# A change to a kernel

A Trainium2 kernel in Tile for eight cores. Each change is traced through the code before it is run; then its result is given, and at the end why.

## The inputs

From the reference program:

~~~python
kernel_name = 'mk_rec_standalone_d1_rec_r8_704400'
_drawn_inputs = setup_float32
def setup_float32(seed: int=0):
    np.random.seed(seed)
    _w = jnp.asarray
    def _rec_inputs():
        import jax
        import jax.numpy as jnp
        _rk = jax.random.key(0)
        r_inputs = -0.00103678 + 1.00048 * jax.random.normal(jax.random.fold_in(_rk, 1), (512, 40, 16), jnp.float32)
        return r_inputs
    r_inputs = _rec_inputs()
    def _L0_rec_setup():
        import jax, jax.numpy as jnp
        import numpy as np
        B, M, D = (256, 40, 16)
        UNITS = [100, 100, 100]
        W_SCALE = 0.05
        key = jax.random.key(0)
        ks = jax.random.split(key, 6)
        inputs = jax.random.normal(ks[0], (B, M, D), dtype=jnp.float32)
        W0 = jax.random.normal(ks[1], (M, M, UNITS[0]), dtype=jnp.float32) * W_SCALE
        W1 = jax.random.normal(ks[2], (M, UNITS[0], UNITS[1]), dtype=jnp.float32) * W_SCALE
        W2 = jax.random.normal(ks[3], (M, UNITS[1], UNITS[2]), dtype=jnp.float32) * W_SCALE
        b0 = jnp.zeros((UNITS[0],), dtype=jnp.float32)
        b1 = jnp.zeros((UNITS[1],), dtype=jnp.float32)
        b2 = jnp.zeros((UNITS[2],), dtype=jnp.float32)
        lin_w = jax.random.normal(ks[4], (sum(UNITS), 1), dtype=jnp.float32) * W_SCALE
        lin_b = jnp.zeros((1,), dtype=jnp.float32)
        return {'inputs': inputs, 'W0': W0, 'W1': W1, 'W2': W2, 'b0': b0, 'b1': b1, 'b2': b2, 'lin_w': lin_w, 'lin_b': lin_b}
    _L0_rec_all = _L0_rec_setup()
    _L0_rec_in = {k: v for k, v in _L0_rec_all.items() if k in ('W0', 'W1', 'W2', 'b0', 'b1', 'b2', 'lin_w', 'lin_b')}
    del _L0_rec_all
    return {'r_inputs': r_inputs, 'L0_rec_W0': _L0_rec_in['W0'], 'L0_rec_W1': _L0_rec_in['W1'], 'L0_rec_W2': _L0_rec_in['W2'], 'L0_rec_b0': _L0_rec_in['b0'], 'L0_rec_b1': _L0_rec_in['b1'], 'L0_rec_b2': _L0_rec_in['b2'], 'L0_rec_lin_w': _L0_rec_in['lin_w'], 'L0_rec_lin_b': _L0_rec_in['lin_b']}
def setup_float32(seed=0):
    import zlib
    import numpy as np
    out = dict(_drawn_inputs(seed))
    spreads = {'L0_rec_b0': (0.0, 0.1), 'L0_rec_b1': (0.0, 0.292), 'L0_rec_b2': (0.0, 0.294)}
    factors = {}
    for name, (base, spread) in spreads.items():
        noise = np.random.default_rng([zlib.crc32(name.encode()), seed]).standard_normal(out[name].shape)
        drawn = base * np.exp(spread * noise) if base else spread * noise
        out[name] = jnp.asarray(drawn.astype(out[name].dtype))
    for name, factor in factors.items():
        out[name] = (out[name] * factor).astype(out[name].dtype)
    return out
def setup_inputs():
    return {k: jnp.asarray(v).astype(jnp.bfloat16) for k, v in setup_float32(0).items()}
~~~

## The kernel

This version passes the check below.

~~~python
import numpy as np
import concourse.bass as bass
import concourse.tile as tile
from concourse import mybir
BF16 = mybir.dt.bfloat16
F32 = mybir.dt.float32
MULT = mybir.AluOpType.mult
ADD = mybir.AluOpType.add
COPY = mybir.ActivationFunctionType.Copy
ENG = mybir.EngineType
M = 40
D = 16
H = 100
JP = 16
JL = 13
NC = 8
BK = 5
CH = 8
GR = 24
ROWS = BK * GR
KD = 60
WIN = M + 1
NT = 1024
NG = NC * JL
LC = BK
XROW = 128 - ROWS
KG = [128 if c < LC else ROWS + (c == LC) for c in range(CH)]
KC = [ROWS + (c == LC) for c in range(CH)]
C_ID, C_SEL = KD, KD + H
SPREAD = 4
C_REP = C_SEL + SPREAD * 128
C_END = C_REP + 128
COPIED = (5, 6, 7, 4)
TWO_ONES = 1.0019378662109375
QC, KC0 = 320, 324
NSEL = M + 1
def input_shard_spec():
    every = ("core_a", "core_b", "hbm")
    return {"r_inputs": (every, None, None), "L0_rec_W2": (every, None, None)}
def _const_table():
    t = np.zeros((H, C_END), np.float32)
    for p in range(H):
        for m in range(KD):
            t[p, m] = float(m % M == p % M)
    for k in range(BK):
        for i in range(GR):
            t[(CH * k + i) % M, C_REP + k * GR + i] = 0.5 if i < CH else 1.0
            for c in range(SPREAD):
                t[CH * k + c, C_SEL + c * 128 + k * GR + i] = 1.0
    for i in range(XROW):
        t[M, C_REP + ROWS + i] = 1.0
        for c in range(SPREAD):
            t[LC * i + c, C_SEL + c * 128 + ROWS + i] = 1.0
    t[:H, C_ID:C_SEL] = np.eye(H)
    return t
def _fold_table():
    f = np.zeros((128, 8), np.float32)
    for p in range(128):
        f[p, p // D] = 1.0
    return f
def kernel(tc, ins, outs):
    nc = tc.nc
    x, w0, w1, w2 = ins["r_inputs"], ins["L0_rec_W0"], ins["L0_rec_W1"], ins["L0_rec_W2"]
    b0, b1, b2 = ins["L0_rec_b0"], ins["L0_rec_b1"], ins["L0_rec_b2"]
    lw, lb = ins["L0_rec_lin_w"], ins["L0_rec_lin_b"]
    out = outs[0]
    const_d = nc.inline_tensor(_const_table().astype(mybir.dt.np(BF16)), name="const_c")
    fold_d = nc.inline_tensor(_fold_table(), name="fold_c")
    with tc.sbuf_pool(name="sb", bufs=1) as sb, tc.psum_pool(name="ps", bufs=1) as ps:
        def bank(name):
            return ps.tile([128, 512], F32, name=name, tag="A", bufs=4)
        def pair(name):
            return ps.tile([128, NT], F32, name=name, tag="B", bufs=2)
        vT = sb.tile([M, H], BF16, name="vT")
        row = sb.tile([1, 64], BF16, name="row")
        rows = sb.tile([1, NC, 64], BF16, name="rows")
        w2t = sb.tile([H, 5, H], BF16, name="w2t")
        l2b = sb.tile([H, H], BF16, name="l2b")
        con = sb.tile([128, C_END], BF16, name="con")
        w1t = sb.tile([M, JL, H], BF16, name="w1t")
        xt = sb.tile([128, NT], BF16, name="xt")
        xp = sb.tile([128, NT], BF16, name="xp")
        P = sb.tile([128, CH, NT], BF16, name="P")
        wall = sb.tile([128, NC, H], BF16, name="wall")
        w0n = sb.tile([M, 5, H], BF16, name="w0n")
        w0t = sb.tile([M, 5, H], BF16, name="w0t")
        s0 = sb.tile([M, 5, H], BF16, name="s0")
        gall = sb.tile([128, NC, CH, JP], BF16, name="gall")
        slin = sb.tile([M, JP], BF16, name="slin")
        s2 = sb.tile([KD, WIN, JP], BF16, name="s2")
        v2 = sb.tile([H, 1 + KD], BF16, name="v2")
        cs = sb.tile([128, 8, NG], F32, name="cs")
        R = sb.tile([128, 8], F32, name="R")
        vec = sb.tile([H, 2], BF16, name="vec")
        bt = sb.tile([H, 2], BF16, name="bt")
        lbt = sb.tile([1, 1], BF16, name="lbt")
        fold = sb.tile([128, 8], F32, name="fold")
        with tc.collective(
            replica_groups=[list(range(NC))],
            shared_outs=[vT[:], wall[0:ROWS], gall[0:ROWS], gall[ROWS:128, :, 0:LC, :], rows[:]], sems=4,
        ) as cc, tc.manual_schedule(engines={ENG.PE, ENG.DVE, ENG.Activation, ENG.Pool, ENG.SP}):
            sem_v, sem_w, sem_g, sem_o = cc.sems
            dummy = sb.tile([128, 512], BF16, name="dummy")
            warm = sb.tile([1, 1], F32, name="warm")
            nc.vector.memset(dummy[:], 0.0)
            nc.vector.memset(xt[:, 0:512].bitcast(F32), TWO_ONES)
            nc.vector.memset(con[:, C_SEL:C_END], 0.0)
            nc.vector.memset(xt[:, 512:NT].bitcast(F32), TWO_ONES)
            xv = x[:, :, :].rearrange("b i d -> i b d")
            def load_x(h, eng):
                eng.dma_start(
                    out=xt[0:M, h * 512:(h + 1) * 512].rearrange("i (b d) -> i b d", d=D),
                    in_=xv[:, h * 32:(h + 1) * 32, :],
                )
            nc.sync.dma_start(out=w2t[:], in_=w2[:, :, :].rearrange("k h l -> h k l"))
            nc.sync.dma_start(out=l2b[:], in_=lw[200:300, :].rearrange("l o -> o l").to_broadcast([H, H]))
            load_x(0, nc.scalar)
            nc.scalar.activation(out=warm[:], in_=dummy[0:1, 0:1], func=COPY)
            pid = nc.sync.partition_id()
            j0 = (13 * pid - 4 * ((pid + 1) >> 3)).with_bounds(min_val=0, max_val=H - JL)
            nc.sync.dma_start(
                out=w0n[:], in_=w0[:, :, :].rearrange("(k r) a j -> r a k j", r=CH)[pid, :, :, :]
            )
            nc.sync.dma_start(
                out=w0t[:], in_=w0[:, :, :].rearrange("a (k r) j -> a r k j", r=CH)[:, pid, :, :]
            )
            nc.sync.dma_start(out=w1t[:], in_=w1[:, bass.ds(j0, JL), :])
            nc.sync.dma_start(out=fold[:], in_=fold_d[:, :])
            nc.sync.dma_start(out=lbt[:], in_=lb[:].unsqueeze(1))
            nc.sync.dma_start(out=bt[:, 0:1], in_=b1[:].unsqueeze(1))
            nc.scalar.dma_start(out=con[0:NSEL, C_SEL:C_END], in_=const_d[0:NSEL, C_SEL:C_END])
            load_x(1, nc.scalar)
            nc.gpsimd.dma_start(out=con[0:H, 0:C_SEL], in_=const_d[:, 0:C_SEL])
            nc.gpsimd.dma_start(out=vec[:], in_=lw[100:300, :].rearrange("(t h) o -> h (t o)", t=2))
            nc.gpsimd.dma_start(out=wall[ROWS:ROWS + 1, LC, :], in_=b0[:].unsqueeze(0))
            nc.gpsimd.dma_start(
                out=gall[ROWS:ROWS + 1, 0:7, LC, 0:JL], in_=lw[0:7 * JL, :].rearrange("(r j) o -> o r j", j=JL)
            )
            nc.gpsimd.dma_start(out=gall[ROWS:ROWS + 1, 7, LC, 0:JL], in_=lw[H - JL:H, :].rearrange("j o -> o j"))
            nc.gpsimd.dma_start(out=bt[:, 1:2], in_=b2[:].unsqueeze(1))
            copied = {}
            for c in COPIED:
                bs = sb.tile([ROWS, NT], BF16, name="bs", tag="bs", bufs=CH)
                nc.sync.dma_start(out=bs[:], in_=xt[c:M:CH, :].unsqueeze(1).to_broadcast([BK, GR, NT]))
                copied[c] = bs
                if c == COPIED[0]:
                    for k in COPIED:
                        if k < LC:
                            nc.sync.dma_start(out=P[ROWS:128, k, :], in_=xt[k:M:LC, :])
            nc.vector.memset(P[96:128, LC, :].bitcast(F32), TWO_ONES)
            nc.vector.memset(s2[:], 0.0)
            nc.vector.memset(slin[:], 0.0)
            nc.vector.memset(cs[:, :, 7 * JL:7 * JL + 1], 1.0)
            nc.vector.memset(cs[:, :, 7 * JL + 1:7 * JL + 4], 0.0)
            def fill(n):
                wp = bank("wp")
                for _ in range(n):
                    nc.tensor.matmul(wp[:], lhsT=dummy[:, 0:128], rhs=dummy[:], start=True, stop=True)
            fill(7)
            v5 = sb.tile([H, 5], BF16, name="v5")
            with nc.allow_low_precision("V feeds a bf16 matmul"):
                for k in range(5):
                    junk = sb.tile([H, H], BF16, name="vjunk", tag="vjunk", bufs=2)
                    nc.vector.scalar_tensor_tensor(
                        out=junk[:], in0=w2t[:, k, :], scalar=1.0, in1=l2b[:], op0=MULT, op1=MULT,
                        accum_out=v5[:, k:k + 1],
                    )
            wid = con[0:M, 0:KD]
            pieces = dict(copied)
            def spread_half(c, h, dst, lo=C_SEL):
                nc.tensor.matmul(
                    dst, lhsT=con[:, lo + c * 128:lo + (c + 1) * 128], rhs=xt[:, h * 512:(h + 1) * 512],
                    start=True, stop=True,
                )
            def replicate(h):
                xr = bank("xr")
                spread_half(0, h, xr[:], lo=C_REP)
                return xr
            def keep(h, xr):
                nc.scalar.activation(out=xp[:, h * 512:(h + 1) * 512], in_=xr[:], func=COPY)
            def spread(c):
                bp = pair("bp")
                for h in range(2):
                    spread_half(c, h, bp[:, h * 512:(h + 1) * 512])
                pieces[c] = bp
            def evac(c):
                bs = sb.tile([128, NT], BF16, name="bs", tag="bs", bufs=CH)
                nc.scalar.activation(out=bs[:], in_=pieces[c][:], func=COPY)
                pieces[c] = bs
            def mult(c, eng=nc.vector):
                n = pieces[c].shape[0]
                eng.tensor_tensor(out=P[0:n, c, :], in0=pieces[c][:], in1=xp[0:n, :], op=MULT)
            def mult_half(c, h, src, eng=nc.vector):
                n = slice(h * 512, (h + 1) * 512)
                q = src.shape[0]
                eng.tensor_tensor(out=P[0:q, c, n], in0=src, in1=xp[0:q, n], op=MULT)
            w1T = sb.tile([H, JL, KD], BF16, name="w1T")
            def turn_w1(j, n):
                w1p = bank("w1p")
                for o in range(n):
                    nc.tensor.matmul(w1p[0:H, o * KD:(o + 1) * KD], lhsT=w1t[:, j + o, :], rhs=wid, start=True, stop=True)
                dst = w1T[:, j:j + n, :].rearrange("h j k -> h (j k)")
                return dst, w1p[0:H, 0:n * KD]
            keep(0, replicate(0))
            vp = bank("vp")
            nc.tensor.matmul(vp[0:5, 0:H], lhsT=v5[:], rhs=con[0:H, C_ID:C_SEL], start=True, stop=True)
            v5T = sb.tile([5, H], BF16, name="v5T")
            nc.vector.tensor_copy(out=v5T[:], in_=vp[0:5, 0:H])
            inc = cc.remote_dma_broadcast_einops(vT[:], v5T[:], remote_sem=sem_v, repeat="R k h -> S (R k) h")
            zero = bank("zero")
            spread_half(0, 0, zero[:])
            xr1 = replicate(1)
            keep(1, xr1)
            zero_h1 = pair("bp")
            spread_half(0, 1, zero_h1[:, 0:512])
            zero1 = sb.tile([128, 512], BF16, name="zero1")
            nc.scalar.activation(out=zero1[:], in_=zero_h1[:, 0:512], func=COPY)
            one = bank("one")
            spread_half(1, 0, one[:])
            dst, w1p = turn_w1(0, 7)
            nc.scalar.activation(out=dst, in_=w1p, func=COPY)
            w1_rest = turn_w1(7, 6)
            nc.vector.tensor_tensor(out=s0[:], in0=w0n[:], in1=w0t[:], op=ADD)
            inc_w = 0
            for k in range(BK):
                for i, n in ((0, min(GR, M - CH * k)), (M - CH * k, GR - M + CH * k)):
                    if n > 0:
                        a, p = (CH * k + i) % M, GR * k + i
                        inc_w += cc.remote_dma_broadcast_einops(
                            wall[p:p + n], s0[a:a + n, k, :], remote_sem=sem_w, repeat="R a j -> S a R j"
                        )
            nc.vector.tensor_copy(out=v2[:, 0:1], in_=vec[:, 0:1])
            mult_half(0, 0, zero[:])
            mult_half(1, 0, one[:])
            cc.wait_inc(sem_v, inc, acquire=[vT[:]])
            v2p = bank("v2p")
            nc.tensor.matmul(v2p[0:H, 0:KD], lhsT=vT[:], rhs=wid, start=True, stop=True)
            nc.vector.tensor_copy(out=v2[:, 1:1 + KD], in_=v2p[0:H, 0:KD])
            nc.vector.tensor_copy(out=w1_rest[0], in_=w1_rest[1])
            mult_half(0, 1, zero1[:], nc.gpsimd)
            spread(2)
            evac(2)
            one = bank("one")
            spread_half(1, 1, one[:])
            mult_half(1, 1, one[:])
            for bk, (j, n) in enumerate(((0, 7), (7, 6))):
                sp = bank("sp")
                spv = sp[0:KD, 0:n * WIN].rearrange("a (j k) -> a j k", k=WIN)
                for o in range(n):
                    nc.tensor.matmul(
                        spv[:, o, :], lhsT=w1T[:, j + o, :], rhs=v2[:, 0:WIN],
                        start=(o == 0), stop=False, skip_group_check=True,
                    )
                nc.tensor.matmul(
                    spv[:, :, 1:WIN], lhsT=v2[:, 1:1 + KD], rhs=w1T[:, j:j + n, 0:M],
                    start=False, stop=True, skip_group_check=True,
                )
                dst = s2[:, :, j:j + n].rearrange("a k j -> a j k")
                if bk == 0:
                    nc.vector.tensor_copy(out=dst, in_=spv)
                else:
                    for o, lhsT, rhs in (
                        (QC, v2[:, 1:1 + KD], bt[:, 0:1]), (KC0, vec[:, 0:1], bt[:, 0:1]), (KC0, vec[:, 1:2], bt[:, 1:2]),
                    ):
                        nc.tensor.matmul(
                            sp[0:lhsT.shape[1], o:o + 1], lhsT=lhsT, rhs=rhs,
                            start=False, stop=True, skip_group_check=True,
                        )
                    nc.scalar.activation(out=dst, in_=spv, func=COPY)
            spread(3)
            evac(3)
            mult(2)
            mult(6)
            nc.vector.tensor_copy(out=slin[:, 0:JL], in_=s2[0:M, 0, 0:JL])
            nc.vector.tensor_copy(out=slin[:, JL:JL + 1], in_=sp[0:M, QC:QC + 1])
            k0 = sb.tile([1, 1], F32, name="k0")
            nc.vector.scalar_tensor_tensor(
                out=k0[:], in0=sp[0:1, KC0:KC0 + 1], scalar=float(D), in1=lbt[:], op0=MULT, op1=ADD
            )
            mult(5, nc.gpsimd)
            inc_g = 0
            for k in range(BK):
                inc_g += cc.remote_dma_broadcast_einops(
                    gall[GR * k:GR * k + GR].rearrange("a r c j -> a r (c j)"),
                    s2[CH * k:CH * k + GR, 1 + CH * k:1 + CH * k + CH, :].rearrange("a c j -> a (c j)"),
                    remote_sem=sem_g, repeat="R a f -> S a R f",
                )
            inc_g += cc.remote_dma_broadcast_einops(
                gall[ROWS:128, :, 0:LC, :], slin[:].rearrange_multi_partition("(i c) j -> i c j", c=LC),
                remote_sem=sem_g, repeat="R i c j -> S i R c j",
            )
            accC = []
            def layer1(c, first=False, last=False):
                for t in range(8):
                    nc.tensor.matmul(
                        accC[t // 4][:, (t % 4) * H:(t % 4 + 1) * H], lhsT=P[0:KC[c], c, t * 128:(t + 1) * 128],
                        rhs=wall[0:KC[c], c, :], start=(first and t % 4 == 0), stop=last, skip_group_check=True,
                    )
            mult(3)
            mult_half(7, 0, pieces[7][:, 0:512])
            mult_half(7, 1, pieces[7][:, 512:NT], nc.gpsimd)
            cc.wait_inc(sem_w, inc_w, acquire=[wall[0:ROWS]])
            accC += [bank("accC"), bank("accC")]
            layer1(0, first=True)
            layer1(1)
            layer1(2)
            layer1(6)
            for h in range(2):
                mult_half(4, h, pieces[4][:, h * 512:(h + 1) * 512])
            cc.wait_inc(sem_g, inc_g, acquire=[gall[0:ROWS], gall[ROWS:128, :, 0:LC, :]])
            nc.vector.tensor_copy(out=gall[:, 7, 0:LC, 0], in_=gall[:, 7, 0:LC, JL])
            nc.vector.memset(gall[:, 7, LC:CH, 0:1], 0.0)
            layer1(5)
            layer1(3)
            layer1(7)
            layer1(4, last=True)
            for bk in range(2):
                av = accC[bk][:, 0:4 * H].rearrange("p (t j) -> p t j", j=H)
                nc.scalar.activation(out=cs[:, bk * 4:bk * 4 + 4, 0:7 * JL], in_=av[:, :, 0:7 * JL], func=COPY)
                nc.scalar.activation(out=cs[:, bk * 4:bk * 4 + 4, 7 * JL + 4:NG], in_=av[:, :, 7 * JL:H], func=COPY)
            for t in range(8):
                acc = pair("accG") if t < 2 else bank("accG")
                for c in range(CH):
                    nc.tensor.matmul(
                        acc[:, 0:NG], lhsT=P[0:KG[c], c, t * 128:(t + 1) * 128], rhs=gall[0:KG[c], :, c, 0:JL],
                        start=(c == 0), stop=(c == CH - 1),
                    )
                junk = sb.tile([128, NG], F32, name="junk", tag="junk", bufs=2)
                nc.vector.scalar_tensor_tensor(
                    out=junk[:], in0=acc[:, 0:NG], scalar=1.0, in1=cs[:, t, :],
                    op0=MULT, op1=MULT, accum_out=R[:, t:t + 1],
                )
            fin = pair("fin")
            for t in range(8):
                nc.tensor.matmul(fin[0:1, t * 8:(t + 1) * 8], lhsT=R[:, t:t + 1], rhs=fold[:], start=True, stop=True)
            nc.vector.tensor_scalar_add(out=row[:], in0=fin[0:1, 0:64], scalar1=k0[:])
            inc = cc.remote_dma_broadcast_einops(rows[:], row[:], remote_sem=sem_o, repeat="R p f -> S p R f")
            cc.wait_inc(sem_o, inc, acquire=[rows[:]])
        nc.sync.dma_start(out=out[:, :].rearrange("n o -> o n"), in_=rows[:].rearrange("p r f -> p (r f)"))
~~~

## The check

Each version is built for the chip and then run in the instruction-level simulator with its race detector on. The run must end, and the outputs must be finite and agree with the reference within bounds. A version can fail by a data race, a semaphore race, a deadlock, NaN or inf, wrong values, a read of memory that it has not written, or a refusal by the build. The simulator fills memory that was never written with NaN and refuses most reads of bytes that still belong to an earlier tile. Tile gives a tile its slot at its first write; tiles of one tag take their slots in the order in which the code first writes them, while other ready work may be reordered; a deadlock over slots is found when the kernel is built. The race detector takes semaphore waits and drains, with what follows from them, as order. Queue order serves between TensorE's matmuls and transposes, except in the row-tile case below; on another engine it does not order a compute instruction's write after an earlier compute instruction's read, whatever the distance. It also counts as data races, when nothing orders them, two engines on one PSUM bank and 32-partition quadrant, reads included; two matmuls from different row tiles of one tiling mode into one bank and quadrant; and two Pool instructions in which different Q7 cores both read or both write the same 16 partitions, the cores being counted from each operand's start partition. A wait on an engine's compute instruction covers its earlier compute instructions. Most reads of SBUF or PSUM bytes last written under another tensor's name are refused, padding included.

## Change 1, to the kernel above

~~~diff
--- before.py
+++ after.py
@@ -71,7 +71,7 @@
             return ps.tile([128, 512], F32, name=name, tag="A", bufs=4)
         def pair(name):
             return ps.tile([128, NT], F32, name=name, tag="B", bufs=2)
-        vT = sb.tile([M, H], BF16, name="vT")
+        v2 = sb.tile([H, 1 + KD], BF16, name="v2")
         row = sb.tile([1, 64], BF16, name="row")
         rows = sb.tile([1, NC, 64], BF16, name="rows")
         w2t = sb.tile([H, 5, H], BF16, name="w2t")
@@ -88,7 +88,6 @@
         gall = sb.tile([128, NC, CH, JP], BF16, name="gall")
         slin = sb.tile([M, JP], BF16, name="slin")
         s2 = sb.tile([KD, WIN, JP], BF16, name="s2")
-        v2 = sb.tile([H, 1 + KD], BF16, name="v2")
         cs = sb.tile([128, 8, NG], F32, name="cs")
         R = sb.tile([128, 8], F32, name="R")
         vec = sb.tile([H, 2], BF16, name="vec")
@@ -97,14 +96,14 @@
         fold = sb.tile([128, 8], F32, name="fold")
         with tc.collective(
             replica_groups=[list(range(NC))],
-            shared_outs=[vT[:], wall[0:ROWS], gall[0:ROWS], gall[ROWS:128, :, 0:LC, :], rows[:]], sems=4,
+            shared_outs=[v2[:, 1:1 + M], wall[0:ROWS], gall[0:ROWS], gall[ROWS:128, :, 0:LC, :], rows[:]], sems=4,
         ) as cc, tc.manual_schedule(engines={ENG.PE, ENG.DVE, ENG.Activation, ENG.Pool, ENG.SP}):
             sem_v, sem_w, sem_g, sem_o = cc.sems
             dummy = sb.tile([128, 512], BF16, name="dummy")
             warm = sb.tile([1, 1], F32, name="warm")
-            nc.vector.memset(dummy[:], 0.0)
+            nc.vector.memset(con[:, C_SEL:C_END].bitcast(F32), 0.0)
             nc.vector.memset(xt[:, 0:512].bitcast(F32), TWO_ONES)
-            nc.vector.memset(con[:, C_SEL:C_END], 0.0)
+            nc.vector.memset(dummy[:].bitcast(F32), 0.0)
             nc.vector.memset(xt[:, 512:NT].bitcast(F32), TWO_ONES)
             xv = x[:, :, :].rearrange("b i d -> i b d")
             def load_x(h, eng):
@@ -114,6 +113,7 @@
                 )
             nc.sync.dma_start(out=w2t[:], in_=w2[:, :, :].rearrange("k h l -> h k l"))
             nc.sync.dma_start(out=l2b[:], in_=lw[200:300, :].rearrange("l o -> o l").to_broadcast([H, H]))
+            nc.scalar.dma_start(out=con[0:NSEL, C_SEL:C_END], in_=const_d[0:NSEL, C_SEL:C_END])
             load_x(0, nc.scalar)
             nc.scalar.activation(out=warm[:], in_=dummy[0:1, 0:1], func=COPY)
             pid = nc.sync.partition_id()
@@ -128,7 +128,6 @@
             nc.sync.dma_start(out=fold[:], in_=fold_d[:, :])
             nc.sync.dma_start(out=lbt[:], in_=lb[:].unsqueeze(1))
             nc.sync.dma_start(out=bt[:, 0:1], in_=b1[:].unsqueeze(1))
-            nc.scalar.dma_start(out=con[0:NSEL, C_SEL:C_END], in_=const_d[0:NSEL, C_SEL:C_END])
             load_x(1, nc.scalar)
             nc.gpsimd.dma_start(out=con[0:H, 0:C_SEL], in_=const_d[:, 0:C_SEL])
             nc.gpsimd.dma_start(out=vec[:], in_=lw[100:300, :].rearrange("(t h) o -> h (t o)", t=2))
@@ -166,6 +165,7 @@
                         accum_out=v5[:, k:k + 1],
                     )
             wid = con[0:M, 0:KD]
+            inc = cc.remote_dma_broadcast_einops(v2[:, 1:1 + M], v5[:], remote_sem=sem_v, repeat="R h k -> S h (R k)")
             pieces = dict(copied)
             def spread_half(c, h, dst, lo=C_SEL):
                 nc.tensor.matmul(
@@ -202,11 +202,6 @@
                 dst = w1T[:, j:j + n, :].rearrange("h j k -> h (j k)")
                 return dst, w1p[0:H, 0:n * KD]
             keep(0, replicate(0))
-            vp = bank("vp")
-            nc.tensor.matmul(vp[0:5, 0:H], lhsT=v5[:], rhs=con[0:H, C_ID:C_SEL], start=True, stop=True)
-            v5T = sb.tile([5, H], BF16, name="v5T")
-            nc.vector.tensor_copy(out=v5T[:], in_=vp[0:5, 0:H])
-            inc = cc.remote_dma_broadcast_einops(vT[:], v5T[:], remote_sem=sem_v, repeat="R k h -> S (R k) h")
             zero = bank("zero")
             spread_half(0, 0, zero[:])
             xr1 = replicate(1)
@@ -232,10 +227,8 @@
             nc.vector.tensor_copy(out=v2[:, 0:1], in_=vec[:, 0:1])
             mult_half(0, 0, zero[:])
             mult_half(1, 0, one[:])
-            cc.wait_inc(sem_v, inc, acquire=[vT[:]])
-            v2p = bank("v2p")
-            nc.tensor.matmul(v2p[0:H, 0:KD], lhsT=vT[:], rhs=wid, start=True, stop=True)
-            nc.vector.tensor_copy(out=v2[:, 1:1 + KD], in_=v2p[0:H, 0:KD])
+            cc.wait_inc(sem_v, inc, acquire=[v2[:, 1:1 + M]])
+            nc.vector.tensor_copy(out=v2[:, 1 + M:1 + KD], in_=v2[:, 1:1 + KD - M])
             nc.vector.tensor_copy(out=w1_rest[0], in_=w1_rest[1])
             mult_half(0, 1, zero1[:], nc.gpsimd)
             spread(2)
~~~

### Trace

1. The diff in order.
 - `v2` [100, 61] bf16 is declared where `vT` [40, 100] stood. `vT` is gone.
 - `shared_outs` lists `v2[:, 1:1 + M]`, columns 1 to 40, in place of `vT[:]`.
 - DVE memsets: `con[:, C_SEL:C_END].bitcast(F32)` first, then the first half of `xt`, then `dummy[:].bitcast(F32)`, then the second half of `xt`.
 - The ACT-queue DMA into `con[0:NSEL, C_SEL:C_END]` moves ahead of `load_x(0)`.
 - The `sem_v` broadcast sends `v5` [100, 5] straight into `v2[:, 1:41]`, and stands before `keep(0, replicate(0))`.
 - Removed: bank `vp`, its matmul, `v5T`, bank `v2p`, its matmul and its evacuation.
 - Added: a DVE copy from `v2[:, 1:21]` to `v2[:, 41:61]`, and `acquire=[v2[:, 1:1 + M]]`.

2. Memsets. C_SEL = 60 + 100 = 160, C_REP = 160 + 512 = 672, C_END = 800. The slice is 640 bf16, which is 320 fp32 words, starting at byte 320, a multiple of 4. `dummy` is 512 bf16, 256 words. The Trainium skill's VectorE page describes issuing zero memsets at 4 bytes per element for whole words at a 4-byte start, with the same bytes left behind. Could the tile bases have lost alignment, since `v2` has 122 bytes per partition near the front? In the kernel before the change `v2` stood directly before `cs`, an F32 tile, and `lbt` (2 bytes) before `fold`, F32; slots are padded to 32-byte units. The alignment holds.

3. Moved `con` DMA. Who writes these bytes, and in what order? The memset writes all 128 partitions of columns 160 to 799, and the DMA then writes rows 0 to 40. The write-after-write pair is in code order, so Tile gives the DMA a wait on the memset. The `warm` activation reads `dummy[0:1, 0:1]`, whose memset still precedes it in code. `fill(7)` and `spread_half` read `dummy` and `con` later. The Pool DMA fills columns 0 to 159, disjoint. ACT's first DMA now waits for DVE's first instruction, which waits for nothing. No cycle forms.

4. Values of the new broadcast. Each core holds 5 of the 40 rows of `L0_rec_W2`, and `v5[h, k]` is the sum over l of W2[k, h, l] times l2[l]. Formerly an identity matmul turned it to [5, 100], rank R landed in rows 5R to 5R+4 of `vT`, and `vT.T @ wid` gave column m the value of V[m % 40, h]. Now `"R h k -> S h (R k)"` puts rank 0 in columns 1 to 5, rank 3 in columns 16 to 20 and rank 7 in columns 36 to 40, so column 1 + m holds V[m, h] for m = 0 to 39. Column 41 + i takes column 1 + i for i = 0 to 19, and (40 + i) % 40 = i. The old products were exact selections of bf16 values with a bf16 result, so the numbers are the same.

5. Coverage of `v2`. Column 0 comes from `vec[:, 0:1]`, columns 1 to 40 from eight ranks times 5, columns 41 to 60 from the copy: 1 + 40 + 20 = 61. The readers `v2[:, 0:WIN]` (0 to 40) and `v2[:, 1:1 + KD]` (1 to 60) find every byte written, on all 100 partitions, under the name `v2`.

6. Does the local write of column 0 collide with incoming remote writes? `nc.vector.tensor_copy(out=v2[:, 0:1], ...)` runs while peers may be writing columns 1 to 40. Its bytes are 0 and 1 of each row; remote data starts at byte 2 and ends at byte 81. The ranges are disjoint. `gall` has the same mix: the shared slice at partitions 120 to 127 is `0:LC`, and Pool DMAs fill the `LC` column of partition 120 in the same tile.

7. Is the new DVE copy ordered after the arrivals? `cc.wait_inc(sem_v, inc, acquire=[v2[:, 1:1 + M]])` precedes it and names the bytes it reads. The first PE reads of `v2` come still later and depend on both the acquired slice and DVE's writes. The copy's source ends at column 20 and its destination starts at 41, so there is no overlap within the instruction. Both operands start at partition 0, and one SBUF input raises no quadrant question. Start bytes 2 and 82 are multiples of the 2-byte element size, which is all the skill's SBUF page requires. No later line writes `v2`.

8. Source side. `v5` is completed by five `accum_out` writes on DVE, and the broadcast needs all of them. Nothing rewrites `v5`, so the sending DMA cannot be overtaken. Whatever queue issues it, the wait ahead of it needs `w2t` and `l2b`, both loaded first on SP. These depend on no broadcast. `inc` is returned by the new call and consumed at the wait before being reassigned for `sem_o`, and `sem_v` has one broadcast as before.

9. DMA shape. 10-byte runs at offsets 2 + 10R are small, which costs speed; 100 partitions give a legal spread over engines, and the completion count comes from the helper. Sub-512-byte writes are described as read-modify-write in the skill's DMA page; does that damage neighbouring ranks' columns? The page gives it as a limit on line rate and states no loss between plain writes, and reports element-aligned DMAs into SBUF as exact on its SBUF counterpart. It closes as cost.

10. Tag A, four banks. The new order is wp, xr, zero, xr, one, w1p, w1p, one, sp, sp, accC, accC, then accG. The first four take four banks. `one` takes wp's after `fill`. The first `w1p` takes the first xr's after `keep(0)`. The second `w1p` needs the second xr's bank, released by `keep(1)` on ACT, or zero's, released by `mult_half(0, 0, zero[:])` on DVE. That multiply needs only `xp` and `zero`, neither behind the second `w1p` on PE. The later `one` can take the first `w1p`'s bank after ACT's copy. The `sp` tiles need DVE to pass its multiplies and the `w1_rest` copy, whose PE inputs are already issued. DVE's wait on `sem_v` needs peers' `v5`, which needs no PSUM at all. No cycle appears, and two fewer tiles ask for banks.

11. Removed waits. The PE matmul on `vT` and DVE's evacuation carried the order remote, PE, DVE, PE. The shorter chain is remote, DVE, PE, and step 7 shows each link. `wid` is still used by `turn_w1`; the identity columns are simply unread.

12. Forecast. The riskiest new access is the DVE copy out of `v2[:, 1:21]`, closed by the wait that acquires `v2[:, 1:1 + M]`; next is the column 0 write beside remote arrivals, closed by disjoint bytes. No fault was found, with a small remainder for the builder's treatment of an odd 2-byte shared slice. The version is expected to pass.

Verdict before the run: it passes the check (chance of passing: 87 in 100).

### Result

The version failed with a data race.

~~~text
concourse.bass_interp.WorkerRaceCondition: Worker process crashed during simulation: 1 (exit code 1), 2 (exit code 1), 5 (exit code 1), 6 (exit code 1), 7 (exit code 1)
Worker 1 raised bass_rust.RaceCondition: Multi-core race on v2_100: prior op issued by core 0, current op issued by core 0 (detected on core 0)
WRITE(v2_100) without proper synchronization with prior op WRITE(v2_100) that updates collective_0_88 to 4, but this WRITE only waited on collective_0_88 >= 0.
The two writes touch different bytes of one aligned 4-byte SBUF block, which the hardware read-modify-writes as a unit.
Prior Instruction I-187 :  PL RemoteDMABroadcastHostgenTriggerAnt wait:S[monotonic_255]>=R[Pool_monotonic_255_cnt] out=[dt.bfloat16@v2_100_set+1:[[61, 100], [1, 40]]] in=[dt.bfloat16@v5_176_set:[[5, 100], [1, 5]]] contiguous_bytes=10 remote_sem=101 remote_sem_name=collective_0_88 local_sem_update=SyncUpdate(sync_type='semaphore', id=125, ant_name='DMAHOSTGEN1_88', update_mode='sem-add-imm', update_value=16, update_reg=None) src_stride_d=0 src_stride_i=262144 src_stride_j=0 dst_stride_s=10 dst_stride_i=262144 dst_stride_j=0 dim_i=100 dim_j=1 dst_shared=False cce=0 cce_dtype=0 replica_group_size [cut]
Current Instruction I-227 : DVE TensorCopy wait:S[DMASW1_88]>=16 out=[dt.bfloat16@v2_100_set:[[61, 100], [1, 1]]] in=[dt.bfloat16@vec_119_set:[[2, 100], [1, 1]]]  update:S[DVE_88]++1 layer=timed_kernel
Prior Instruction Traceback:
File "kernel.py", line 168, in kernel
inc = cc.remote_dma_broadcast_einops(v2[:, 1:1 + M], v5[:], remote_sem=sem_v, repeat="R h k -> S h (R k)")
~~~

## Trying a fix

The message names core 0's remote broadcast I-187 into `v2` from column 1, and core 0's DVE copy I-227 into column 0, which waited only for `collective_0_88 >= 0`. Column 0 is bytes 0 and 1, rank 0's run is bytes 2 to 11, so both write the block of bytes 0 to 3. Change 1 set this off by making `v2[:, 1:1 + M]` the remote destination. Between ranks a block is shared too: `contiguous_bytes=10` and `dst_stride_s=10` end rank 1's run at byte 21 and start rank 2's at 22, inside block 20 to 23; the message does not report that pair. A repair can give each rank whole words. An F32 landing tile does so with 20-byte runs, and DVE alone then writes `v2`.

~~~diff
--- before.py
+++ after.py
@@ -73,4 +73,5 @@
             return ps.tile([128, NT], F32, name=name, tag="B", bufs=2)
         v2 = sb.tile([H, 1 + KD], BF16, name="v2")
+        vall = sb.tile([H, M], F32, name="vall")
         row = sb.tile([1, 64], BF16, name="row")
         rows = sb.tile([1, NC, 64], BF16, name="rows")
@@ -97,5 +98,5 @@
         with tc.collective(
             replica_groups=[list(range(NC))],
-            shared_outs=[v2[:, 1:1 + M], wall[0:ROWS], gall[0:ROWS], gall[ROWS:128, :, 0:LC, :], rows[:]], sems=4,
+            shared_outs=[vall[:], wall[0:ROWS], gall[0:ROWS], gall[ROWS:128, :, 0:LC, :], rows[:]], sems=4,
         ) as cc, tc.manual_schedule(engines={ENG.PE, ENG.DVE, ENG.Activation, ENG.Pool, ENG.SP}):
             sem_v, sem_w, sem_g, sem_o = cc.sems
@@ -157,5 +158,5 @@
                     nc.tensor.matmul(wp[:], lhsT=dummy[:, 0:128], rhs=dummy[:], start=True, stop=True)
             fill(7)
-            v5 = sb.tile([H, 5], BF16, name="v5")
+            v5 = sb.tile([H, 5], F32, name="v5")
             with nc.allow_low_precision("V feeds a bf16 matmul"):
                 for k in range(5):
@@ -166,5 +167,5 @@
                     )
             wid = con[0:M, 0:KD]
-            inc = cc.remote_dma_broadcast_einops(v2[:, 1:1 + M], v5[:], remote_sem=sem_v, repeat="R h k -> S h (R k)")
+            inc = cc.remote_dma_broadcast_einops(vall[:], v5[:], remote_sem=sem_v, repeat="R h k -> S h (R k)")
             pieces = dict(copied)
             def spread_half(c, h, dst, lo=C_SEL):
@@ -228,6 +229,7 @@
             mult_half(0, 0, zero[:])
             mult_half(1, 0, one[:])
-            cc.wait_inc(sem_v, inc, acquire=[v2[:, 1:1 + M]])
-            nc.vector.tensor_copy(out=v2[:, 1 + M:1 + KD], in_=v2[:, 1:1 + KD - M])
+            cc.wait_inc(sem_v, inc, acquire=[vall[:]])
+            nc.vector.tensor_copy(out=v2[:, 1:1 + M], in_=vall[:])
+            nc.vector.tensor_copy(out=v2[:, 1 + M:1 + KD], in_=vall[:, 0:KD - M])
             nc.vector.tensor_copy(out=w1_rest[0], in_=w1_rest[1])
             mult_half(0, 1, zero1[:], nc.gpsimd)
~~~

Each rank now writes bytes 20R to 20R+19 of `vall`, so no 4-byte block has two remote writers and no local write enters it. Both DVE copies wait for `sem_v` through the acquired tile and round the F32 sums to bf16 once. Neighbouring DVE writes within `v2` resemble those already made into `slin`. The tile adds 160 bytes per partition. The small risks are the F32 `accum_out` beside a bf16 `junk` and a fault hidden behind this one. Chance of passing: 88 in 100.

The patched version passed the check.

The run confirms that the race is gone and the outputs agree; the patched version was not run on a chip. The patch cures the fault: each remote piece fills whole 4-byte blocks of `vall`, and the direct send of `v5` without the PE round trip stays. It gives up landing straight in `v2`: one more DVE copy, and 20-byte pieces for 10-byte ones. The overlap between ranks was not run apart from that at column 0. No other printed place needs mending.

## Why change 1 failed

The deciding rule comes from the message: an engine's write and a remote DMA's write to different bytes of one aligned 4-byte SBUF block conflict when unordered, because the hardware read-modify-writes it as a unit. `cc.wait_inc` could not order the column 0 copy: it executes nothing and does not hold earlier accesses, and the copy stands before it in the code.

Before the change, each rank's rows went to partitions of their own in `vT`, 200 bytes each, and only DVE wrote `v2`. The message ascribes the block rule to the hardware; no lost bytes were measured on a chip here.

The trace in hindsight. Step 6 went wrong: "The ranges are disjoint." Disjoint bytes were taken as enough, without asking the granularity of a 10-byte write that begins 2 bytes into a 4-byte block. Its own numbers, bytes 0 and 1 against byte 2, show one shared block.

The `gall` analogy there proves nothing: with JP = 16 each slot is 32 bytes, so the local `LC` column starts on its own block.

Step 9 raised the read-modify-write question and closed it as cost. That an element-aligned DMA writes exactly its bytes speaks for one writer, not for two unordered writers in one block. The start 2 would have shown rank 0's run sharing a block with the column 0 copy. Step 12 repeated "closed by disjoint bytes", naming the right access and clearing it on the wrong ground.

The patched version has neither overlap.

To carry over. When a remote broadcast lands in a tile in pieces that start or end off a 4-byte boundary, round each writer's range out to aligned 4-byte blocks and look in each block for a local engine's write that is not ordered against the arrival.
